# A change to a kernel

A Trainium2 kernel in Tile for eight cores. Each change is traced through the code before it is run; then its result is given, and at the end why.

## The inputs

From the reference program:

~~~python
kernel_name = 'mk_prb_d1_jaxref_r4_ad87c6'
~~~

The reference program's inputs, by name, type and shape, before any split over the cores:

~~~text
L0_attn_x: bfloat16 [2, 2048, 256]
L0_attn_slope_rate: bfloat16 [8, 1, 1]
L0_attn_qkvu_w: bfloat16 [1024, 256]
L0_attn_qkvu_b: bfloat16 [1024]
L0_attn_out_w: bfloat16 [256, 256]
L0_attn_out_b: bfloat16 [256]
L0_attn_theta: bfloat16 [8, 1, 32]
L0_ffn_w_router: bfloat16 [256, 8]
L0_ffn_w1: bfloat16 [8, 256, 1024]
L0_ffn_b1: bfloat16 [8, 1024]
L0_ffn_w2: bfloat16 [8, 1024, 256]
L0_ffn_b2: bfloat16 [8, 256]
~~~

## The kernel

This version passes the check below.

~~~python
import contextlib
import numpy as np
import ml_dtypes
from concourse import bass, mybir
from concourse.libnrt import CoreAddress, get_dma_mask_from_physical, logical_to_physical_core_id
ACT = mybir.ActivationFunctionType
ALU = mybir.AluOpType
AX = mybir.AxisListType
F32 = mybir.dt.float32
BF16 = mybir.dt.bfloat16
F16 = mybir.dt.float16
I32 = mybir.dt.int32
GROUPS = [list(range(8))]
TWO_PI = 6.283185
HALF_PI = 1.5707963
MAGIC = 12582912.0
CAP = 96
CP = CAP + 2
NP = 512 + CAP
def input_shard_spec():
    return {"L0_attn_x": ("core_a", ("core_b", "hbm"), None)}
def _consts():
    p = np.arange(128)
    cb = np.concatenate(
        [
            np.eye(128),
            p[:, None] < p[None, :],
            np.ones((128, 128)),
            p[None, :] >= p[:, None],
            (p[:, None] // 32) == (p[None, :] // 32),
        ],
        axis=1,
    ).astype(ml_dtypes.bfloat16)
    cs = np.zeros((128, 88), np.float32)
    cs[:, 0:8] = np.arange(8)[None, :] - 8
    cs[:, 8:12] = p[:, None] + 128 * np.arange(4)[None, :]
    cs[:, 12:16] = (p[:, None] // 32) == np.arange(4)[None, :]
    e = np.arange(8)
    cs[:, 16:80] = (e[None, :] < e[:, None]).astype(np.float32).reshape(1, 64)
    cs[:, 80:88] = np.arange(8)[None, :]
    cf = np.zeros((8, 128, 17), np.float32)
    for c in range(8):
        cf[c, :, 0] = (c % 4) * 512
        for r in range(8):
            cf[c, :, 1 + r] = (r // 4) == (c // 4)
            cf[c, :, 9 + r] = (r // 4) == (c // 4) and r < c
    return cb, cs, cf.reshape(8 * 128, 17)
def kernel(tc, ins, outs):
    nc = tc.nc
    x = ins["L0_attn_x"]
    out = outs[0]
    cb_np, cs_np, cf_np = _consts()
    cb_d = nc.inline_tensor(cb_np, name="const_bf16")
    cs_d = nc.inline_tensor(cs_np, name="const_f32")
    cf_d = nc.inline_tensor(cf_np, name="const_core")
    with (
        tc.sbuf_pool(name="cst", bufs=1) as cst,
        tc.sbuf_pool(name="wrk", bufs=3) as wrk,
        tc.psum_pool(name="ps", bufs=7) as ps,
        tc.psum_pool(name="acc", bufs=1) as accp,
    ):
        def bank(dtype=F32, cols=512, name="bank"):
            return ps.tile([128, cols], dtype, name=name, tag="bank")
        with tc.manual_schedule(
            engines={mybir.EngineType.PE, mybir.EngineType.Activation, mybir.EngineType.DVE, mybir.EngineType.Pool}
        ):
            posi = cst.tile([128, 512], F32, name="posi")
            nc.gpsimd.iota(posi[:], [[1, 512]], base=0, channel_multiplier=0, allow_small_or_imprecise_dtypes=True)
            warm = cst.tile([128, 512], BF16, name="warm")
            nc.vector.memset(warm[:], 0.0)
            epsb = cst.tile([128, 1], F32, name="epsb")
            nc.vector.memset(epsb[:], 1e-5)
            eps6 = cst.tile([128, 1], F32, name="eps6")
            nc.vector.memset(eps6[:], 1e-6)
            hpi = cst.tile([128, 1], F32, name="hpi")
            nc.vector.memset(hpi[:], HALF_PI)
            x_sb = cst.tile([128, 4, 256], BF16, name="x_sb")
            nc.sync.dma_start(out=x_sb[:], in_=x[0].rearrange("(i p) c -> p i c", p=128))
            pida = nc.scalar.partition_id()
            cf = cst.tile([128, 17], F32, name="cf")
            nc.scalar.dma_start(out=cf[:], in_=cf_d[bass.ds(pida * 128, 128), :])
            theta = cst.tile([128, 2], BF16, name="theta")
            with nc.allow_non_contiguous_dma(reason="256 theta values, one per partition"):
                nc.sync.dma_start(
                    out=theta[:],
                    in_=ins["L0_attn_theta"].rearrange("h o d -> (h o d)").rearrange("(r c) -> c r", c=128),
                )
            cb = cst.tile([128, 640], BF16, name="cb")
            nc.sync.dma_start(out=cb[:], in_=cb_d[:, :])
            wq = cst.tile([128, 8, 256], BF16, name="wq")
            wq_src = ins["L0_attn_qkvu_w"].rearrange("(j p) c -> p j c", p=128)
            nc.sync.dma_start(out=wq[:, 2:6], in_=wq_src[:, 2:6])
            wr = cst.tile([128, 2, 8], BF16, name="wr")
            nc.sync.dma_start(out=wr[:], in_=ins["L0_ffn_w_router"].rearrange("(k p) e -> p k e", p=128))
            dummy = cst.tile([128, 1], F32, name="dummy")
            nc.scalar.activation(dummy[:], epsb[:], ACT.Sqrt)
            nc.sync.dma_start(out=wq[:, 0:2], in_=wq_src[:, 0:2])
            slope = cst.tile([128, 8], BF16, name="slope")
            nc.sync.dma_start(
                out=slope[:], in_=ins["L0_attn_slope_rate"].rearrange("h a b -> (a b) h").to_broadcast([128, 8])
            )
            cs_ = cst.tile([128, 88], F32, name="cs_")
            nc.sync.dma_start(out=cs_[:], in_=cs_d[:, :])
            nc.sync.dma_start(out=wq[:, 6:8], in_=wq_src[:, 6:8])
            rows = cst.tile([88, 128], BF16, name="rows")
            nc.gpsimd.dma_start(out=rows[64:72, :], in_=ins["L0_attn_qkvu_b"].rearrange("(r c) -> r c", c=128))
            nc.gpsimd.dma_start(out=rows[0:64, :], in_=ins["L0_ffn_b1"].rearrange("e (f c) -> (e f) c", c=128))
            nc.gpsimd.dma_start(out=rows[72:88, :], in_=ins["L0_ffn_b2"].rearrange("e (f c) -> (e f) c", c=128))
            queued = []
            def stream(out, in_):
                dma = nc.sync.dma_start(out=out, in_=in_)
                if len(queued) >= 3:
                    tc.add_manual_dep(
                        dma.ins,
                        queued[-3].ins.name,
                        mybir.DependencyInfo(mybir.DependencyClass.Sync, mybir.DependencyReason.DATA),
                        reason="short DMA queue",
                    )
                queued.append(dma)
            w1 = []
            w2 = []
            wo = cst.tile([128, 2, 256], BF16, name="wo")
            bv = cst.tile([128, 256], BF16, name="bv")
            bo = cst.tile([128, 256], BF16, name="bo")
            for e in range(8):
                a = cst.tile([128, 2, 1024], BF16, name=f"w1_{e}")
                stream(out=a[:], in_=ins["L0_ffn_w1"][e].rearrange("(k p) f -> p k f", p=128))
                if e == 0:
                    nc.sync.dma_start(
                        out=bv[:], in_=ins["L0_attn_qkvu_b"][512:768].unsqueeze(0).to_broadcast([128, 256])
                    )
                b = cst.tile([128, 8, 256], BF16, name=f"w2_{e}")
                stream(out=b[:], in_=ins["L0_ffn_w2"][e].rearrange("(k p) c -> p k c", p=128))
                w1.append(a)
                w2.append(b)
                if e == 1:
                    stream(out=wo[:], in_=ins["L0_attn_out_w"].rearrange("(j p) c -> p j c", p=128))
                    nc.sync.dma_start(out=bo[:], in_=ins["L0_attn_out_b"][:].unsqueeze(0).to_broadcast([128, 256]))
            ident = cb[:, 0:128]
            strictu = cb[:, 128:256]
            ones = cb[:, 256:384]
            tri = cb[:, 384:512]
            bd = cb[:, 512:640]
            iota16 = cst.tile([128, 512], F16, name="iota16")
            nc.gpsimd.iota(iota16[:], [[1, 512]], base=0, channel_multiplier=0, allow_small_or_imprecise_dtypes=True)
            ebase = cst.tile([128, 8], F32, name="ebase")
            nc.gpsimd.memset(ebase[:], float(np.float32(np.e)))
            S = accp.tile([128, 4, 128], F32, name="S")
            def warmup(n):
                for _ in range(n):
                    nc.tensor.matmul(
                        S[:].rearrange("p q c -> p (q c)"), warm[:, 0:128], warm[:], start=True, stop=True
                    )
            warmup(6)
            nc.scalar.activation(posi[:], posi[:], ACT.Identity, bias=cf[:, 0:1])
            thp = cst.tile([128, 2], F32, name="thp")
            nc.gpsimd.tensor_scalar(thp[:], theta[:], float(1.0 / (2 * np.pi)), None, ALU.mult)
            us = []
            ts = []
            for a in range(2):
                u = cst.tile([128, 512], F32, name=f"ang_u{a}")
                nc.gpsimd.tensor_scalar(u[:], posi[:], thp[:, a : a + 1], 0.0, ALU.mult, ALU.add)
                us.append(u)
                t = cst.tile([128, 512], F32, name=f"ang_t{a}")
                nc.gpsimd.tensor_scalar(t[:], posi[:], thp[:, a : a + 1], MAGIC, ALU.mult, ALU.add)
                ts.append(t)
            XG = cst.tile([128, 2, NP], BF16, name="XG")
            nc.gpsimd.memset(XG[:, :, 512:NP], 0.0)
            em1 = cst.tile([128, 8], F32, name="em1")
            nc.gpsimd.tensor_tensor(em1[:], ebase[:], slope[:], ALU.pow)
            nc.gpsimd.tensor_scalar(em1[:], em1[:], -1.0, None, ALU.add)
            em1x = cst.tile([128, 2, 4], F32, name="em1x")
            nc.gpsimd.tensor_tensor(
                em1x[:],
                em1[:].rearrange("p (a j) -> p a j", a=2),
                cs_[:, 12:16].unsqueeze(1).to_broadcast([128, 2, 4]),
                ALU.mult,
            )
            maskE = cst.tile([128, 4, 2, 128], BF16, name="maskE")
            def head_mask(h):
                nc.gpsimd.tensor_scalar(maskE[:, h % 4, h // 4, :], tri, em1[:, h : h + 1], None, ALU.mult)
            for h in (0, 4, 1, 5, 2, 6):
                head_mask(h)
            YT = cst.tile([128, 2, NP], BF16, name="YT")
            base = cst.tile([128, 4, 128], BF16, name="base")
            id16 = cst.tile([128, 128], F16, name="id16")
            Sall = cst.tile([128, 8, 128], BF16, name="Sall")
            state_exchange = contextlib.ExitStack()
            cc = state_exchange.enter_context(
                tc.collective(replica_groups=GROUPS, shared_outs=[Sall[:]], sems=1)
            )
            st = cst.tile([128, 4, 6], F32, name="st")
            mv = cst.tile([128, 4, 2], F32, name="mv")
            for i in range(4):
                nc.vector.bn_stats(st[:, i, :], x_sb[:, i, :])
            for i in range(4):
                nc.vector.bn_aggr(mv[:, i, :], st[:, i, :])
            xT = cst.tile([128, 2, 512], BF16, name="xT")
            xTb = []
            for k in range(2):
                b = bank(BF16, 512)
                for i in range(4):
                    nc.tensor.transpose(b[:, i * 128 : (i + 1) * 128], x_sb[:, i, k * 128 : (k + 1) * 128], ident)
                xTb.append(b)
            nc.scalar.copy(xT[:, 0, :], xTb[0][:])
            nc.vector.tensor_copy(xT[:, 1, :], xTb[1][:])
            wT = cst.tile([128, 2, 1024], BF16, name="wT")
            def weight_group(g, eng=None):
                b = bank(BF16, 512)
                for q in range(4):
                    j, k = 2 * g + q % 2, q // 2
                    nc.tensor.transpose(b[:, q * 128 : (q + 1) * 128], wq[:, j, k * 128 : (k + 1) * 128], ident)
                if eng is None:
                    return b
                eng(wT[:, :, g * 256 : (g + 1) * 256], b[:].rearrange("p (k o) -> p k o", k=2))
            warmup(1)
            wg1 = weight_group(1)
            rstd = cst.tile([128, 4], F32, name="rstd")
            nc.scalar.activation(rstd[:], mv[:, :, 1], ACT.Sqrt, bias=epsb[:])
            nc.scalar.activation(dummy[:], epsb[:], ACT.Silu)
            nc.vector.reciprocal(rstd[:], rstd[:])
            lg = bank(F32, 512, name="lg")
            for i in range(4):
                for k in range(2):
                    nc.tensor.matmul(
                        lg[:, i * 8 : (i + 1) * 8], xT[:, k, i * 128 : (i + 1) * 128], wr[:, k, :], start=k == 0, stop=k == 1
                    )
            for k in range(2):
                nc.tensor.matmul(lg[:, 32:40], ones, wr[:, k, :], start=k == 0, stop=k == 1)
            pt = bank(BF16, 128)
            nc.tensor.transpose(pt[:, 0:88], rows[:], ident[0:88, 0:88])
            cols = cst.tile([128, 88], F32, name="cols")
            nc.scalar.copy(cols[:], pt[:, 0:88])
            nc.scalar.copy(wT[:, :, 256:512], wg1[:].rearrange("p (k o) -> p k o", k=2))
            xn = cst.tile([128, 4, 256], BF16, name="xn")
            lgs = cst.tile([128, 8], F32, name="lgs")
            L = cst.tile([128, 4, 8], F32, name="L")
            mx = cst.tile([128, 4], F32, name="mx")
            d = cst.tile([128, 4, 8], F32, name="d")
            eq = cst.tile([128, 4, 8], F32, name="eq")
            sel = cst.tile([128, 4], F32, name="sel")
            mask = cst.tile([128, 4, 8], BF16, name="mask")
            below = cst.tile([128, 4, 8], BF16, name="below")
            eidb = cs_[:, 0:8].unsqueeze(1).to_broadcast([128, 4, 8])
            def normed(i):
                nc.vector.tensor_scalar(
                    xn[:, i, :], x_sb[:, i, :], mv[:, i, 0:1], rstd[:, i : i + 1], ALU.subtract, ALU.mult
                )
            normed(0)
            nc.vector.tensor_copy(lgs[:], lg[:, 32:40])
            normed(1)
            nc.vector.tensor_tensor(
                L[:], lgs[:].unsqueeze(1).to_broadcast([128, 4, 8]), mv[:, :, 0:1].to_broadcast([128, 4, 8]), ALU.mult
            )
            normed(2)
            nc.vector.tensor_tensor(L[:], lg[:, 0:32].rearrange("p (i e) -> p i e", e=8), L[:], ALU.subtract)
            normed(3)
            nc.vector.tensor_reduce(mx[:], L[:], AX.X, ALU.max)
            nc.vector.tensor_tensor(d[:], L[:], mx[:].unsqueeze(2).to_broadcast([128, 4, 8]), ALU.subtract)
            nc.vector.scalar_tensor_tensor(eq[:], d[:], 0.0, eidb, ALU.is_ge, ALU.mult)
            warmup(3)
            xnT = cst.tile([128, 2, 512], BF16, name="xnT")
            xb = [bank(BF16, 512) for k in range(2)]
            for i in range(4):
                for k in range(2):
                    nc.tensor.transpose(xb[k][:, i * 128 : (i + 1) * 128], xn[:, i, k * 128 : (k + 1) * 128], ident)
            nc.vector.tensor_reduce(sel[:], eq[:], AX.X, ALU.min)
            nc.vector.tensor_copy(xnT[:, 0, :], xb[0][:])
            nc.vector.tensor_tensor(mask[:], eidb, sel[:].unsqueeze(2).to_broadcast([128, 4, 8]), ALU.is_equal)
            nc.vector.tensor_tensor(below[:], eidb, sel[:].unsqueeze(2).to_broadcast([128, 4, 8]), ALU.is_gt)
            nc.scalar.copy(xnT[:, 1, :], xb[1][:])
            qT = cst.tile([128, 2, 512], BF16, name="qT")
            kT = cst.tile([128, 2, 512], BF16, name="kT")
            uT = cst.tile([128, 2, 512], BF16, name="uT")
            KR = cst.tile([128, 2, 2, 512], BF16, name="KR")
            QR = cst.tile([128, 2, 2, 512], BF16, name="QR")
            sn = cst.tile([128, 2, 512], BF16, name="sn")
            cs = cst.tile([128, 2, 512], BF16, name="cs")
            V = cst.tile([128, 4, 256], BF16, name="V")
            def project(dst, j, a, func):
                b = bank()
                for k in range(2):
                    nc.tensor.matmul(
                        b[:], wT[:, k, (j + a) * 128 : (j + a + 1) * 128], xnT[:, k, :], start=k == 0, stop=k == 1
                    )
                nc.scalar.activation(dst[:, a, :], b[:], func, bias=cols[:, 64 + j + a : 65 + j + a])
            def reduced(a):
                t = ts[a]
                f = ts[a]
                nc.vector.scalar_tensor_tensor(f[:], t[:], MAGIC, us[a][:], ALU.subtract, ALU.subtract)
                return f
            def sincos(a, f):
                g = us[a]
                if a:
                    nc.vector.tensor_scalar(
                        g[:].bitcast(I32), f[:].bitcast(I32), 0x7FFFFFFF, None, ALU.bitwise_and
                    )
                nc.scalar.activation(sn[:, a, :], f[:], ACT.Sin, scale=TWO_PI)
                if not a:
                    nc.scalar.activation(g[:], f[:], ACT.Abs)
                nc.scalar.activation(cs[:, a, :], g[:], ACT.Sin, bias=hpi[:], scale=-TWO_PI)
            def vbank(i2):
                b = bank()
                for i in range(2):
                    for k in range(2):
                        nc.tensor.matmul(
                            b[:, i * 256 : (i + 1) * 256],
                            xnT[:, k, (2 * i2 + i) * 128 : (2 * i2 + i + 1) * 128],
                            wT[:, k, 512:768],
                            start=k == 0,
                            stop=k == 1,
                        )
                return b
            def vout(i2, b):
                nc.vector.tensor_tensor(
                    V[:, 2 * i2 : 2 * i2 + 2, :],
                    b[:].rearrange("p (i c) -> p i c", i=2),
                    bv[:].unsqueeze(1).to_broadcast([128, 2, 256]),
                    ALU.add,
                )
            def rotate(dst, src, a, s, eng=None):
                (eng or nc.vector).tensor_tensor(dst[:, a, s, :], src[:, a, :], (sn if s else cs)[:, a, :], ALU.mult)
            warmup(1)
            project(kT, 2, 0, ACT.Silu)
            rk = bank(F32, 512, name="rk")
            for jj in range(4):
                nc.tensor.matmul(rk[:, 32:40], ones, below[:, jj, :], start=jj == 0, stop=jj == 3)
            for jj in range(4):
                nc.tensor.matmul(
                    rk[:, 0:32],
                    ones,
                    below[:, jj, :].unsqueeze(1).to_broadcast([128, 4, 8]),
                    start=jj == 0,
                    stop=False,
                    skip_group_check=True,
                )
            for i in range(4):
                for jj in range(i + 1):
                    nc.tensor.matmul(
                        rk[:, i * 8 : (i + 1) * 8],
                        strictu if jj == i else ones,
                        mask[:, jj, :],
                        start=False,
                        stop=jj == i,
                        skip_group_check=True,
                    )
            project(kT, 2, 1, ACT.Silu)
            weight_group(0, nc.scalar.copy)
            f0 = reduced(0)
            rm = cst.tile([128, 4, 8], F32, name="rm")
            nc.vector.tensor_tensor(rm[:], rk[:, 0:32].rearrange("p (i e) -> p i e", e=8), mask[:], ALU.mult)
            slot = cst.tile([128, 4], F32, name="slot")
            nc.vector.tensor_reduce(slot[:], rm[:], AX.X, ALU.add)
            offi = cst.tile([128, 8], I32, name="offi")
            nc.vector.tensor_copy(offi[:], rk[:, 32:40])
            G = cst.tile([128, 4, 512], BF16, name="G")
            for i in range(4):
                nc.vector.tensor_scalar(G[:, i, :], iota16[:], slot[:, i : i + 1], None, ALU.is_equal)
            weight_group(2, nc.scalar.copy)
            sincos(0, f0)
            f1 = reduced(1)
            xgb = [bank(name=f"xg{k}") for k in range(2)]
            for i in range(4):
                for k in range(2):
                    nc.tensor.matmul(
                        xgb[k][:], xn[:, i, k * 128 : (k + 1) * 128], G[:, i, :], start=i == 0, stop=i == 3
                    )
            nc.vector.tensor_copy(XG[:, 0, 0:512], xgb[0][:])
            nc.scalar.copy(XG[:, 1, 0:512], xgb[1][:])
            v0 = vbank(0)
            project(qT, 0, 0, ACT.Silu)
            project(qT, 0, 1, ACT.Silu)
            sincos(1, f1)
            v1 = vbank(1)
            em1p = cst.tile([128, 2], F32, name="em1p")
            nc.vector.tensor_reduce(em1p[:], em1x[:], AX.X, ALU.add)
            for s in (1, 0):
                rotate(KR, kT, 0, s)
            vout(0, v0)
            slot16 = cst.tile([128, 4], F16, name="slot16")
            nc.vector.tensor_copy(slot16[:], slot[:])
            negb = cst.tile([128, 64], F32, name="negb")
            nc.vector.tensor_scalar(negb[:], cols[:, 0:64], -1.0, None, ALU.mult)
            hTb = []
            for r in range(3):
                t = cst.tile([128, 8, CP], BF16, name=f"hT{r}")
                nc.vector.memset(t[:, :, CAP : CAP + 1], 0.0)
                hTb.append(t)
            XE = []
            offr = {}
            def window_at(e):
                offr[e] = nc.values_load(
                    offi[0:1, e : e + 1],
                    engines=[mybir.EngineType.Pool],
                    min_val=0,
                    max_val=512,
                    skip_runtime_bounds_check_because="a prefix sum of the counts of 512 tokens",
                )
            def window(e):
                t = cst.tile([128, 2, CAP], BF16, name=f"XE{e}")
                nc.gpsimd.tensor_copy(t[:], XG[:, :, bass.ds(offr[e], CAP)])
                XE.append(t)
            def layer1(e):
                hT = hTb[e % 3]
                for g in range(2):
                    hb = bank(cols=4 * CAP)
                    for f in range(4):
                        ft = g * 4 + f
                        for k in range(2):
                            nc.tensor.matmul(
                                hb[:, f * CAP : (f + 1) * CAP],
                                w1[e][:, k, ft * 128 : (ft + 1) * 128],
                                XE[e][:, k, :],
                                start=k == 0,
                                stop=k == 1,
                            )
                    if g == 0:
                        for f in range(4):
                            nc.scalar.activation(
                                hT[:, f, 0:CAP],
                                hb[:, f * CAP : (f + 1) * CAP],
                                ACT.Relu,
                                bias=cols[:, e * 8 + f : e * 8 + f + 1],
                            )
                    else:
                        nc.vector.tensor_copy(hT[:, 4:8, CAP], cols[:, e * 8 + 4 : e * 8 + 8])
                        nc.vector.tensor_tensor(
                            hT[:, 4:8, 0:CAP],
                            hb[:].rearrange("p (f n) -> p f n", f=4),
                            negb[:, e * 8 + 4 : e * 8 + 8].unsqueeze(2).to_broadcast([128, 4, CAP]),
                            ALU.max,
                        )
            yes = []
            def layer2(e, on_act=False):
                hT = hTb[e % 3]
                yb = bank(cols=2 * CP, name="yb")
                for c in range(2):
                    for ft in range(8):
                        nc.tensor.matmul(
                            yb[:, c * CP : c * CP + CAP + 1],
                            w2[e][:, ft, c * 128 : (c + 1) * 128],
                            hT[:, ft, 0 : CAP + 1],
                            start=ft == 0,
                            stop=ft == 7,
                        )
                yv = yb[:].rearrange("p (c n) -> p c n", c=2)
                yc = wrk.tile([128, 2], F32, name="yc", bufs=2)
                nc.vector.tensor_tensor(yc[:], yv[:, :, CAP], cols[:, 72 + 2 * e : 74 + 2 * e], ALU.add)
                last = e == 7
                if last:
                    place = nc.values_load(
                        offi[0:1, e : e + 1],
                        engines=[mybir.EngineType.DVE],
                        min_val=0,
                        max_val=512,
                        skip_runtime_bounds_check_because="a prefix sum of the counts of 512 tokens",
                    )
                    dst = YT[:, :, bass.ds(place, CAP)]
                else:
                    ye = cst.tile([128, 2, CAP], BF16, name=f"ye{e}")
                    dst = ye[:]
                    yes.append(ye)
                if on_act:
                    for c in range(2):
                        nc.scalar.activation(dst[:, c, :], yv[:, c, 0:CAP], ACT.Identity, bias=yc[:, c : c + 1])
                else:
                    nc.vector.tensor_tensor(
                        dst, yv[:, :, 0:CAP], yc[:].unsqueeze(2).to_broadcast([128, 2, CAP]), ALU.add
                    )
            def place_rows(e):
                nc.gpsimd.tensor_copy(YT[:, :, bass.ds(offr[e], CAP)], yes[e][:])
            for e in range(4):
                window_at(e)
            for e in range(3):
                window(e)
            bdm = cst.tile([128, 2, 128], BF16, name="bdm")
            for a in range(2):
                nc.gpsimd.tensor_scalar(bdm[:, a, :], bd, em1p[:, a : a + 1], None, ALU.mult)
            window(3)
            for e in range(4, 8):
                window_at(e)
                window(e)
            for h in (3, 7):
                head_mask(h)
            for s in (1, 0):
                rotate(QR, qT, 1, s, nc.gpsimd)
            nc.gpsimd.memset(base[:], 0.0)
            nc.gpsimd.tensor_copy(id16[:], ident)
            kt = cst.tile([128, 4, 4, 128], BF16, name="kt")
            def ktrans(i, eng):
                b = bank(BF16, 512)
                for q in range(4):
                    nc.tensor.transpose(b[:, q * 128 : (q + 1) * 128], KR[:, q // 2, q % 2, i * 128 : (i + 1) * 128], ident)
                eng(kt[:, i].rearrange("p q c -> p (q c)"), b[:])
            Ac = cst.tile([128, 3, 4, 128], BF16, name="Ac")
            def state_step(i):
                for q in range(4):
                    nc.tensor.matmul(
                        S[:, q, :],
                        kt[:, i, q, :],
                        V[:, i, (q // 2) * 128 : (q // 2) * 128 + 128],
                        start=i == 0 and q == 0,
                        stop=True,
                        skip_group_check=True,
                    )
                if i < 3:
                    nc.vector.tensor_tensor(
                        Ac[:, i].rearrange("p (a s) c -> p a s c", a=2),
                        S[:].rearrange("p (a s) c -> p a s c", a=2),
                        bdm[:].unsqueeze(2).to_broadcast([128, 2, 2, 128]),
                        ALU.mult,
                    )
            layer1(0)
            for s in (1, 0):
                rotate(KR, kT, 1, s)
            vout(1, v1)
            layer1(1)
            ktrans(0, nc.scalar.copy)
            ktrans(1, nc.scalar.copy)
            layer2(0)
            ktrans(2, nc.scalar.copy)
            ktrans(3, nc.scalar.copy)
            state_step(0)
            layer1(2)
            state_step(1)
            layer2(1, True)
            state_step(2)
            layer1(3)
            state_step(3)
            Sm = cst.tile([128, 4, 32], BF16, name="Sm")
            for j in range(4):
                nc.vector.tensor_copy(
                    Sm[32 * j : 32 * j + 32], S[32 * j : 32 * j + 32, :, 32 * j : 32 * j + 32]
                )
            for s in (1, 0):
                rotate(QR, qT, 0, s)
            (recv,) = cc.sems
            inc = cc.remote_dma_broadcast_einops(
                Sall[:], Sm[:].rearrange("p q c -> p (q c)"), remote_sem=recv, repeat="R p f -> S p R f"
            )
            nc.gpsimd.tensor_tensor(d[:], d[:], rstd[:].unsqueeze(2).to_broadcast([128, 4, 8]), ALU.mult)
            xo = cst.tile([128, 4, 256], F32, name="xo")
            for i in range(4):
                nc.gpsimd.tensor_tensor(xo[:, i, :], x_sb[:, i, :], bo[:], ALU.add)
            Em = cst.tile([128, 4, 4, 2, 128], BF16, name="Em")
            def energies(c2):
                eb = [bank(name=f"eb{j}") for j in range(4)]
                for c in range(2):
                    for a in range(2):
                        for s in range(2):
                            for j in range(4):
                                i = 2 * c2 + c
                                sl = slice(i * 128, (i + 1) * 128)
                                pp = slice(32 * j, 32 * j + 32)
                                o = (c * 2 + a) * 128
                                nc.tensor.matmul(
                                    eb[j][:, o : o + 128], KR[pp, a, s, sl], QR[pp, a, s, sl], start=s == 0, stop=s == 1
                                )
                for j in range(4):
                    nc.vector.tensor_tensor(
                        Em[:, j, 2 * c2 : 2 * c2 + 2],
                        eb[j][:].rearrange("p (c a n) -> p c a n", c=2, a=2),
                        maskE[:, j].unsqueeze(1).to_broadcast([128, 2, 2, 128]),
                        ALU.mult,
                    )
            sr = bank(F32, 512, name="sr")
            for i in range(4):
                nc.tensor.matmul(
                    sr[:, i * 128 : (i + 1) * 128],
                    slot16[:, i : i + 1].to_broadcast([128, 128]),
                    id16[:],
                    start=True,
                    stop=True,
                )
            srow = cst.tile([128, 512], F16, name="srow")
            nc.scalar.copy(srow[:], sr[:])
            weight_group(3, nc.scalar.copy)
            layer2(2, True)
            energies(0)
            th = cst.tile([128, 4, 8], F32, name="th")
            woT = cst.tile([128, 2, 256], BF16, name="woT")
            b = bank(BF16, 512)
            for q in range(4):
                j, k = q % 2, q // 2
                nc.tensor.transpose(b[:, q * 128 : (q + 1) * 128], wo[:, j, k * 128 : (k + 1) * 128], ident)
            nc.scalar.copy(woT[:], b[:].rearrange("p (k o) -> p k o", k=2))
            layer1(4)
            project(uT, 6, 0, ACT.Identity)
            project(uT, 6, 1, ACT.Identity)
            layer2(3, True)
            nc.scalar.activation(th[:], d[:], ACT.Tanh, scale=0.5)
            energies(1)
            cc.wait_inc(recv, inc, acquire=[Sall[:]])
            state_exchange.close()
            mine = [cst.tile([128, 256], BF16, name=f"mine{i}") for i in range(4)]
            every = [cst.tile([128, 8, 256], BF16, name=f"every{i}") for i in range(4)]
            out_exchange = contextlib.ExitStack()
            cc = out_exchange.enter_context(
                tc.collective(replica_groups=GROUPS, shared_outs=[t[:] for t in every], sems=4)
            )
            coef = cst.tile([128, 8, 2], F32, name="coef")
            nc.gpsimd.tensor_tensor(
                coef[:],
                cf[:, 9:17].unsqueeze(2).to_broadcast([128, 8, 2]),
                em1p[:].unsqueeze(1).to_broadcast([128, 8, 2]),
                ALU.mult,
            )
            nc.gpsimd.tensor_tensor(coef[:], coef[:], cf[:, 1:9].unsqueeze(2).to_broadcast([128, 8, 2]), ALU.add)
            prod = cst.tile([128, 8, 4, 32], F32, name="prod")
            nc.gpsimd.tensor_tensor(
                prod[:].rearrange("p r (a s) c -> p (r a) (s c)", a=2),
                Sall[:].rearrange("p r (a f) -> p (r a) f", a=2),
                coef[:].rearrange("p r a -> p (r a)").unsqueeze(2).to_broadcast([128, 16, 64]),
                ALU.mult,
            )
            layer1(5)
            bs = cst.tile([128, 128], F32, name="bs")
            nc.vector.tensor_reduce(bs[:], prod[:].rearrange("p r q c -> p (q c) r"), AX.X, ALU.add)
            for j in range(4):
                nc.gpsimd.tensor_copy(
                    base[32 * j : 32 * j + 32, :, 32 * j : 32 * j + 32],
                    bs[32 * j : 32 * j + 32].rearrange("p (q c) -> p q c", q=4),
                )
            layer2(4, True)
            for e in range(5):
                place_rows(e)
            GT = cst.tile([128, 4, 512], BF16, name="GT")
            for s in range(4):
                nc.vector.tensor_scalar(GT[:, s, :], srow[:], cs_[:, 8 + s : 9 + s], None, ALU.is_equal)
            for i in range(3):
                nc.vector.tensor_tensor(Ac[:, i], Ac[:, i], base[:], ALU.add)
            yT = cst.tile([128, 4, 2, 128], BF16, name="yT")
            sq = cst.tile([128, 4, 2, 128], BF16, name="sq")
            ra = cst.tile([128, 4], F32, name="ra")
            t1 = cst.tile([128, 4, 256], F32, name="t1")
            def attention(i):
                sl = slice(i * 128, (i + 1) * 128)
                ob = bank(cols=256, name="ob")
                before = Ac[:, i - 1] if i else base
                for a in range(2):
                    oa = ob[:, a * 128 : (a + 1) * 128]
                    for j in range(4):
                        nc.tensor.matmul(
                            ob[32 * j : 32 * j + 32, a * 128 : (a + 1) * 128],
                            V[:, i, a * 128 + 32 * j : a * 128 + 32 * j + 32],
                            Em[:, j, i, a, :],
                            start=a == 0,
                            stop=True,
                            skip_group_check=True,
                        )
                    for s in range(2):
                        nc.tensor.matmul(
                            oa, before[:, a * 2 + s, :], QR[:, a, s, sl], start=False, stop=True, skip_group_check=True
                        )
                ov = ob[:].rearrange("p (a n) -> p a n", a=2)
                nc.scalar.activation(sq[:, i], ov, ACT.Square)
                nc.vector.tensor_tensor(yT[:, i], ov, uT[:, :, sl], ALU.mult)
            def project_out(i):
                pb = bank(name="pb")
                for a in range(2):
                    nc.tensor.matmul(pb[:, 256:257], sq[:, i, a, :], ones[:, 0:1], start=a == 0, stop=a == 1)
                for a in range(2):
                    nc.tensor.matmul(pb[:, 0:256], yT[:, i, a, :], woT[:, a, :], start=a == 0, stop=a == 1)
                return pb
            def residual(i, pb):
                nc.scalar.activation(ra[:, i : i + 1], pb[:, 256:257], ACT.Sqrt, bias=eps6[:], scale=1.0 / 256)
                nc.vector.reciprocal(ra[:, i : i + 1], ra[:, i : i + 1])
                nc.vector.scalar_tensor_tensor(
                    t1[:, i, :], pb[:, 0:256], ra[:, i : i + 1], xo[:, i, :], ALU.mult, ALU.add
                )
            layer1(6)
            layer2(5, True)
            place_rows(5)
            nc.scalar.activation(dummy[:], epsb[:], ACT.Sqrt)
            layer1(7)
            attention(0)
            attention(1)
            layer2(6, True)
            place_rows(6)
            den = cst.tile([128, 4, 8], F32, name="den")
            nc.vector.tensor_scalar(den[:], th[:], -1.0, 1.0, ALU.mult, ALU.add)
            nc.vector.reciprocal(den[:], den[:])
            nc.vector.scalar_tensor_tensor(th[:], th[:], 1.0, den[:], ALU.add, ALU.mult)
            gate = cst.tile([128, 4], F32, name="gate")
            nc.vector.tensor_reduce(gate[:], th[:], AX.X, ALU.add)
            nc.vector.reciprocal(gate[:], gate[:])
            pb0 = project_out(0)
            layer2(7)
            residual(0, pb0)
            pb1 = project_out(1)
            attention(2)
            Y = cst.tile([128, 4, 256], BF16, name="Y")
            for s in range(4):
                b = bank(BF16, 256)
                for c in range(2):
                    nc.tensor.transpose(b[:, c * 128 : (c + 1) * 128], YT[:, c, s * 128 : (s + 1) * 128], ident)
                (nc.scalar.copy if s % 2 else nc.vector.tensor_copy)(Y[:, s, :], b[:])
            def finish(i):
                mo = bank(name="mo")
                for s in range(4):
                    nc.tensor.matmul(
                        mo[:, 0:256], GT[:, s, i * 128 : (i + 1) * 128], Y[:, s, :], start=s == 0, stop=s == 3
                    )
                nc.vector.scalar_tensor_tensor(
                    mine[i][:], mo[:, 0:256], gate[:, i : i + 1], t1[:, i, :], ALU.mult, ALU.add
                )
            finish(0)
            residual(1, pb1)
            attention(3)
            finish(1)
            pb2 = project_out(2)
            residual(2, pb2)
            finish(2)
            pb3 = project_out(3)
            residual(3, pb3)
            finish(3)
            with out_exchange:
                for arm in tc.SwitchCoreId([mybir.EngineType.Pool], n=256):
                    rank = arm.logical % 8
                    node4 = arm.node_id_4
                    me = logical_to_physical_core_id(arm.logical, node4)
                    others = [logical_to_physical_core_id(arm.logical - rank + r, node4) for r in range(8)]
                    masks = [get_dma_mask_from_physical(p, others[0]) for p in others]
                    if rank == 0:
                        cc.wait_entry_barrier(synchronizes=[t[:] for t in every])
                        for i in range(4):
                            cc.wait_inc(
                                cc.sems[i], sum(bin(m).count("1") for m in masks[1:]), acquire=[every[i][:]]
                            )
                    else:
                        to = CoreAddress.from_physical(others[0])
                        for i in range(4):
                            cc.remote_dma(
                                every[i][:, rank, :],
                                mine[i][:],
                                remote_sem=cc.sems[i],
                                pid=to.pnc,
                                routing_id=to.rid,
                                dma_engine_mask=masks[rank],
                            )
            pid = nc.sync.partition_id()
            ov = out.rearrange("b n c -> (b n) c").rearrange("(r i p) c -> p i r c", r=8, i=4)
            with tc.If(pid == 0):
                for i in range(4):
                    nc.sync.dma_start(out=ov[:, i, 0], in_=mine[i][:])
                    if i:
                        nc.sync.dma_start(out=ov[:, i - 1, 1:8], in_=every[i - 1][:, 1:8, :])
                nc.sync.dma_start(out=ov[:, 3, 1:8], in_=every[3][:, 1:8, :])
~~~

## The check

Each version is built for the chip and then run in the instruction-level simulator with its race detector on. The run must end, and the outputs must be finite and agree with the reference within bounds. A version can fail by a data race, a semaphore race, a deadlock, NaN or inf, wrong values, a read of memory that it has not written, or a refusal by the build. The simulator fills memory that was never written with NaN and refuses most reads of bytes that still belong to an earlier tile. Tile gives a tile its slot at its first write; tiles of one tag take their slots in the order in which the code first writes them, while other ready work may be reordered; a deadlock over slots is found when the kernel is built. The race detector takes semaphore waits and drains, with what follows from them, as order. Queue order serves between TensorE's matmuls and transposes, except in the row-tile case below; on another engine it does not order a compute instruction's write after an earlier compute instruction's read, whatever the distance. It also counts as data races, when nothing orders them, two engines on one PSUM bank and 32-partition quadrant, reads included; two matmuls from different row tiles of one tiling mode into one bank and quadrant; and two Pool instructions in which different Q7 cores both read or both write the same 16 partitions, the cores being counted from each operand's start partition. A wait on an engine's compute instruction covers its earlier compute instructions. Most reads of SBUF or PSUM bytes last written under another tensor's name are refused, padding included.

## Change 1, to the kernel above

~~~diff
--- before.py
+++ after.py
@@ -179,7 +179,7 @@
             maskE = cst.tile([128, 4, 2, 128], BF16, name="maskE")
             def head_mask(h):
                 nc.gpsimd.tensor_scalar(maskE[:, h % 4, h // 4, :], tri, em1[:, h : h + 1], None, ALU.mult)
-            for h in (0, 4, 1, 5, 2, 6):
+            for h in (0, 4, 1):
                 head_mask(h)
             YT = cst.tile([128, 2, NP], BF16, name="YT")
             base = cst.tile([128, 4, 128], BF16, name="base")
@@ -265,9 +265,9 @@
                 for k in range(2):
                     nc.tensor.transpose(xb[k][:, i * 128 : (i + 1) * 128], xn[:, i, k * 128 : (k + 1) * 128], ident)
             nc.vector.tensor_reduce(sel[:], eq[:], AX.X, ALU.min)
-            nc.vector.tensor_copy(xnT[:, 0, :], xb[0][:])
             nc.vector.tensor_tensor(mask[:], eidb, sel[:].unsqueeze(2).to_broadcast([128, 4, 8]), ALU.is_equal)
             nc.vector.tensor_tensor(below[:], eidb, sel[:].unsqueeze(2).to_broadcast([128, 4, 8]), ALU.is_gt)
+            nc.vector.tensor_copy(xnT[:, 0, :], xb[0][:])
             nc.scalar.copy(xnT[:, 1, :], xb[1][:])
             qT = cst.tile([128, 2, 512], BF16, name="qT")
             kT = cst.tile([128, 2, 512], BF16, name="kT")
@@ -289,16 +289,10 @@
                 f = ts[a]
                 nc.vector.scalar_tensor_tensor(f[:], t[:], MAGIC, us[a][:], ALU.subtract, ALU.subtract)
                 return f
-            def sincos(a, f):
-                g = us[a]
-                if a:
-                    nc.vector.tensor_scalar(
-                        g[:].bitcast(I32), f[:].bitcast(I32), 0x7FFFFFFF, None, ALU.bitwise_and
-                    )
-                nc.scalar.activation(sn[:, a, :], f[:], ACT.Sin, scale=TWO_PI)
-                if not a:
-                    nc.scalar.activation(g[:], f[:], ACT.Abs)
-                nc.scalar.activation(cs[:, a, :], g[:], ACT.Sin, bias=hpi[:], scale=-TWO_PI)
+            def magnitude(a, f):
+                nc.vector.tensor_scalar(us[a][:].bitcast(I32), f[:].bitcast(I32), 0x7FFFFFFF, None, ALU.bitwise_and)
+            def cosine(a):
+                nc.scalar.activation(cs[:, a, :], us[a][:], ACT.Sin, bias=hpi[:], scale=-TWO_PI)
             def vbank(i2):
                 b = bank()
                 for i in range(2):
@@ -320,8 +314,6 @@
                 )
             def rotate(dst, src, a, s, eng=None):
                 (eng or nc.vector).tensor_tensor(dst[:, a, s, :], src[:, a, :], (sn if s else cs)[:, a, :], ALU.mult)
-            warmup(1)
-            project(kT, 2, 0, ACT.Silu)
             rk = bank(F32, 512, name="rk")
             for jj in range(4):
                 nc.tensor.matmul(rk[:, 32:40], ones, below[:, jj, :], start=jj == 0, stop=jj == 3)
@@ -344,9 +336,10 @@
                         stop=jj == i,
                         skip_group_check=True,
                     )
+            f0 = reduced(0)
+            project(kT, 2, 0, ACT.Silu)
+            nc.scalar.activation(sn[:, 0, :], f0[:], ACT.Sin, scale=TWO_PI)
             project(kT, 2, 1, ACT.Silu)
-            weight_group(0, nc.scalar.copy)
-            f0 = reduced(0)
             rm = cst.tile([128, 4, 8], F32, name="rm")
             nc.vector.tensor_tensor(rm[:], rk[:, 0:32].rearrange("p (i e) -> p i e", e=8), mask[:], ALU.mult)
             slot = cst.tile([128, 4], F32, name="slot")
@@ -357,8 +350,7 @@
             for i in range(4):
                 nc.vector.tensor_scalar(G[:, i, :], iota16[:], slot[:, i : i + 1], None, ALU.is_equal)
             weight_group(2, nc.scalar.copy)
-            sincos(0, f0)
-            f1 = reduced(1)
+            magnitude(0, f0)
             xgb = [bank(name=f"xg{k}") for k in range(2)]
             for i in range(4):
                 for k in range(2):
@@ -367,16 +359,15 @@
                     )
             nc.vector.tensor_copy(XG[:, 0, 0:512], xgb[0][:])
             nc.scalar.copy(XG[:, 1, 0:512], xgb[1][:])
+            f1 = reduced(1)
+            magnitude(1, f1)
             v0 = vbank(0)
-            project(qT, 0, 0, ACT.Silu)
-            project(qT, 0, 1, ACT.Silu)
-            sincos(1, f1)
+            cosine(0)
             v1 = vbank(1)
             em1p = cst.tile([128, 2], F32, name="em1p")
             nc.vector.tensor_reduce(em1p[:], em1x[:], AX.X, ALU.add)
             for s in (1, 0):
                 rotate(KR, kT, 0, s)
-            vout(0, v0)
             slot16 = cst.tile([128, 4], F16, name="slot16")
             nc.vector.tensor_copy(slot16[:], slot[:])
             negb = cst.tile([128, 64], F32, name="negb")
@@ -400,7 +391,7 @@
                 t = cst.tile([128, 2, CAP], BF16, name=f"XE{e}")
                 nc.gpsimd.tensor_copy(t[:], XG[:, :, bass.ds(offr[e], CAP)])
                 XE.append(t)
-            def layer1(e):
+            def layer1(e, all_act=False):
                 hT = hTb[e % 3]
                 for g in range(2):
                     hb = bank(cols=4 * CAP)
@@ -414,13 +405,16 @@
                                 start=k == 0,
                                 stop=k == 1,
                             )
-                    if g == 0:
+                    if g == 0 or all_act:
+                        if g:
+                            nc.vector.memset(hT[:, 4:8, CAP : CAP + 1], 0.0)
                         for f in range(4):
+                            ft = g * 4 + f
                             nc.scalar.activation(
-                                hT[:, f, 0:CAP],
+                                hT[:, ft, 0:CAP],
                                 hb[:, f * CAP : (f + 1) * CAP],
                                 ACT.Relu,
-                                bias=cols[:, e * 8 + f : e * 8 + f + 1],
+                                bias=cols[:, e * 8 + ft : e * 8 + ft + 1],
                             )
                     else:
                         nc.vector.tensor_copy(hT[:, 4:8, CAP], cols[:, e * 8 + 4 : e * 8 + 8])
@@ -480,12 +474,8 @@
             for e in range(4, 8):
                 window_at(e)
                 window(e)
-            for h in (3, 7):
+            for h in (5, 2, 6, 3, 7):
                 head_mask(h)
-            for s in (1, 0):
-                rotate(QR, qT, 1, s, nc.gpsimd)
-            nc.gpsimd.memset(base[:], 0.0)
-            nc.gpsimd.tensor_copy(id16[:], ident)
             kt = cst.tile([128, 4, 4, 128], BF16, name="kt")
             def ktrans(i, eng):
                 b = bank(BF16, 512)
@@ -511,10 +501,20 @@
                         ALU.mult,
                     )
             layer1(0)
+            nc.scalar.activation(sn[:, 1, :], f1[:], ACT.Sin, scale=TWO_PI)
+            cosine(1)
+            vout(0, v0)
             for s in (1, 0):
                 rotate(KR, kT, 1, s)
+            layer1(1)
             vout(1, v1)
-            layer1(1)
+            weight_group(0, nc.scalar.copy)
+            project(qT, 0, 0, ACT.Silu)
+            project(qT, 0, 1, ACT.Silu)
+            for s in (1, 0):
+                rotate(QR, qT, 1, s, nc.gpsimd)
+            nc.gpsimd.memset(base[:], 0.0)
+            nc.gpsimd.tensor_copy(id16[:], ident)
             ktrans(0, nc.scalar.copy)
             ktrans(1, nc.scalar.copy)
             layer2(0)
@@ -613,7 +613,8 @@
                 coef[:].rearrange("p r a -> p (r a)").unsqueeze(2).to_broadcast([128, 16, 64]),
                 ALU.mult,
             )
-            layer1(5)
+            layer1(5, True)
+            nc.scalar.activation(dummy[:], epsb[:], ACT.Sqrt)
             bs = cst.tile([128, 128], F32, name="bs")
             nc.vector.tensor_reduce(bs[:], prod[:].rearrange("p r q c -> p (q c) r"), AX.X, ALU.add)
             for j in range(4):
@@ -624,16 +625,13 @@
             layer2(4, True)
             for e in range(5):
                 place_rows(e)
-            GT = cst.tile([128, 4, 512], BF16, name="GT")
-            for s in range(4):
-                nc.vector.tensor_scalar(GT[:, s, :], srow[:], cs_[:, 8 + s : 9 + s], None, ALU.is_equal)
             for i in range(3):
                 nc.vector.tensor_tensor(Ac[:, i], Ac[:, i], base[:], ALU.add)
             yT = cst.tile([128, 4, 2, 128], BF16, name="yT")
             sq = cst.tile([128, 4, 2, 128], BF16, name="sq")
             ra = cst.tile([128, 4], F32, name="ra")
             t1 = cst.tile([128, 4, 256], F32, name="t1")
-            def attention(i):
+            def attention(i, out=True):
                 sl = slice(i * 128, (i + 1) * 128)
                 ob = bank(cols=256, name="ob")
                 before = Ac[:, i - 1] if i else base
@@ -652,6 +650,11 @@
                         nc.tensor.matmul(
                             oa, before[:, a * 2 + s, :], QR[:, a, s, sl], start=False, stop=True, skip_group_check=True
                         )
+                if out:
+                    weighted(i, ob)
+                return ob
+            def weighted(i, ob):
+                sl = slice(i * 128, (i + 1) * 128)
                 ov = ob[:].rearrange("p (a n) -> p a n", a=2)
                 nc.scalar.activation(sq[:, i], ov, ACT.Square)
                 nc.vector.tensor_tensor(yT[:, i], ov, uT[:, :, sl], ALU.mult)
@@ -671,10 +674,12 @@
             layer1(6)
             layer2(5, True)
             place_rows(5)
-            nc.scalar.activation(dummy[:], epsb[:], ACT.Sqrt)
             layer1(7)
             attention(0)
             attention(1)
+            GT = cst.tile([128, 4, 512], BF16, name="GT")
+            for s in range(4):
+                nc.vector.tensor_scalar(GT[:, s, :], srow[:], cs_[:, 8 + s : 9 + s], None, ALU.is_equal)
             layer2(6, True)
             place_rows(6)
             den = cst.tile([128, 4, 8], F32, name="den")
@@ -687,8 +692,7 @@
             pb0 = project_out(0)
             layer2(7)
             residual(0, pb0)
-            pb1 = project_out(1)
-            attention(2)
+            ob2 = attention(2, False)
             Y = cst.tile([128, 4, 256], BF16, name="Y")
             for s in range(4):
                 b = bank(BF16, 256)
@@ -704,6 +708,8 @@
                 nc.vector.scalar_tensor_tensor(
                     mine[i][:], mo[:, 0:256], gate[:, i : i + 1], t1[:, i, :], ALU.mult, ALU.add
                 )
+            pb1 = project_out(1)
+            weighted(2, ob2)
             finish(0)
             residual(1, pb1)
             attention(3)
~~~

### Trace

1. The diff in order:
- Early `head_mask` keeps h = 0, 4, 1. The others go later in the Pool stream (`maskE`).
- The DVE copy of `xb[0]` into `xnT[:, 0]` moves after `mask` and `below`.
- `sincos` is split into `magnitude` (DVE, `us[a]`) and `cosine` (ACT, `cs`), with the sine inline.
- A `warmup(1)` goes. `rk` matmuls precede the kT projections, and `reduced(0)` moves up.
- `weight_group(0)` and both qT projections move after `layer1(1)`.
- `reduced(1)`, `magnitude(1)` and `cosine(0)` are placed around `vbank`. `vout(0)` and `vout(1)` move past `layer1(0)` and `layer1(1)`.
- `layer1` gains `all_act`, used for e = 5.
- The Pool rotation of `QR`, `base` memset and `id16` copy move down.
- The dummy Sqrt moves up and `GT` moves down.
- `attention` is split from `weighted`. `ob2` stays open over the Y transposes, and `project_out(1)` moves after them.

2. Masks: do all eight slices of `maskE` exist before `energies(0)`? Early: 0, 4, 1. Late: 5, 2, 6, 3, 7. The union is 0..7, and the late loop is in program order before `energies(0)`. Their inputs `tri` and `em1` are old. `em1` is written on Pool long before, and partitions start at 0 on every operand, so each Q7 core keeps its own 16 partitions.

3. Reordered DVE copy: `xnT[:, 0]` is first read by `project(kT, 2, 0)`, which comes later. `rk` reads only `ones`, `strictu`, `below` and `mask`, all written by DVE before it. No backward dependency arises.

4. Angles, a = 0: `f0 = reduced(0)` reads `ts[0]` and `us[0]` from Pool and overwrites `ts[0]`. `magnitude(0, f0)` then overwrites `us[0]`, which `reduced(0)` had read on the same queue. Is that write after read ordered? `magnitude` also reads `f0`, the output of `reduced(0)`. The Trainium skill's Vector page says a same-engine read-after-write needs a semaphore; Tile emits that wait, and a wait on the instruction covers its read too. For a = 1 the sequence is the same. `us[0]` is no longer touched by an ACT Abs, and clearing the sign bit of f gives the same |f|. With |f| at most 0.5, the cosine argument runs from π/2 down to about −π/2, so values match the old ones.

5. Who writes `sn` and `cs` before each rotate? `sn[:, 0]` comes between the kT projections and `cosine(0)` after `vbank(0)`; `rotate(KR, kT, 0, s)` follows both. `sn[:, 1]` and `cosine(1)` follow `layer1(0)`, and `rotate(KR, kT, 1, s)` follows them. `QR` for a = 1 on Pool follows both `project(qT, ...)` calls; `QR` for a = 0 comes after `state_step(3)`. All are written before read.

6. Weights: kT uses `wT` columns 256:512 (group 1, copied early). `vbank` uses 512:768, from `weight_group(2)` ahead of it. qT uses 0:256, from `weight_group(0)`, now immediately ahead of the projections. uT uses group 3, unchanged.

7. Bank slots, seven in tag "bank", one per tile. The engines run in written order, so a cycle needs a new tile whose slot is held by a tile with its last reader further on. First stretch: `xgb` two tiles read at once; v0, v1 open; `layer1(0)` adds two, giving at most 4 open. `vout(0)` releases v0; `layer1(1)` adds two beside v1; `vout(1)` releases v1. Even strictly rotating slots are safe: from v0, tiles v1, hb, hb come before `vout(0)`; from v1 four tiles come before `vout(1)`. Both counts are below seven.

8. Second stretch: `pb0` is opened before `layer2(7)` and read by `residual(0, pb0)` after it, with only yb between. Then ob2, four Y banks and pb1 are opened before `weighted(2, ob2)`: six tiles counting ob2. The next, mo of `finish(0)`, is the seventh and its alloc comes after `weighted`. pb1 is read by `residual(1, pb1)` after one mo. The limit is not reached.

9. Early stretch: `rk` is opened, then kT's two banks, then `rm` and `offi` read rk before `weight_group(2)`. That is 3 open. The `lg` readers precede all of it, so no slot is held forward.

10. PSUM flags: the removed `warmup(1)` wrote only S. `state_step(0)` at q = 0 has `start=True`, which the Trainium skill's PSUM page says clears bits for the whole bank over the written quadrants, so S begins afresh. `rk`'s flag order is untouched. ob2 stays complete while other banks are written. ACT's Square and DVE's multiply both read ob2's bank; Tile serializes a same-bank pair of two engines.

11. `layer1(5, True)`: hT is `hTb[2]`, last used by e = 2. Its column CAP in rows 4:8 held biases from e = 2. The added `nc.vector.memset(hT[:, 4:8, CAP : CAP + 1], 0.0)` clears it. Rows 0:4 still hold zero from the first memset. ACT writes relu(h + b) for ft = 0..7 with bias column 40 + ft, at most 47, within 64. `layer2(5)` then gets yc = 0 + b2, and y = W2·relu(h + b) + b2. In the old form max(h, −b) plus the b column gave the same sum. `layer2(2)`'s reads precede `layer1(5)` in order, and tile tracking makes both writers wait. e = 8 does not exist, so no later expert inherits the zeros.

12. Pool moves: the memset of `base` at partitions 0:128 and the later copies into `base[32 * j : ...]` for j = 1, 2, 3 use different Q7 cores on the same partitions. Are they ordered? The copies read `bs`, made by DVE from `prod`, which Pool writes after the memset; the wait chain Pool to DVE to Pool covers the earlier memset. `id16` is ready before `sr`.

13. Remaining places: `GT` is written from `srow` before `finish(0)`. The dummy Sqrt changes only the time of a table load. `project_out(1)` reads `sq[:, 1]` and `yT[:, 1]` from `attention(1)`; `weighted(2, ob2)` precedes `project_out(2)`. No caller of `sincos` remains, and the parameter `out` is local to `attention`. No tile is added to SBUF, and exchange lines are unchanged.

14. Weighing: every moved read has its writer earlier, and no bank is held across a seventh allocation. The riskiest new access is `layer1(5, True)` with stale column CAP, closed by the memset in the g = 1 branch. Next is ob2 across five allocations, closed by `weighted(2, ob2)` before `finish(0)`. The forecast is a pass.

Verdict before the run: it passes the check (chance of passing: 93 in 100).

### Result

The version passed the check.

## Why change 1 passed

A near version read memory that it had not written, or went out of bounds:

~~~text
concourse.bass_interp.WorkerFailure: Worker process crashed during simulation: 1 (exit code 1), 2 (exit code 1), 3 (exit code 1), 4 (exit code 1), 5 (exit code 1), 6 (exit code 1), 7 (exit code 1), 8 (exit code 1)
Worker 1 raised RuntimeError: Attempt to read data for sbuf tensor qT_310 (id: 71) accessed memory that's uninitialized
(The other workers' errors are in this exception's `raised`, and on stderr.)
~~~

From that version to this one:

~~~diff
--- before.py
+++ after.py
@@ -477,8 +477,4 @@
             for h in (5, 2, 6, 3, 7):
                 head_mask(h)
-            for s in (1, 0):
-                rotate(QR, qT, 1, s, nc.gpsimd)
-            nc.gpsimd.memset(base[:], 0.0)
-            nc.gpsimd.tensor_copy(id16[:], ident)
             kt = cst.tile([128, 4, 4, 128], BF16, name="kt")
             def ktrans(i, eng):
@@ -516,4 +512,8 @@
             project(qT, 0, 0, ACT.Silu)
             project(qT, 0, 1, ACT.Silu)
+            for s in (1, 0):
+                rotate(QR, qT, 1, s, nc.gpsimd)
+            nc.gpsimd.memset(base[:], 0.0)
+            nc.gpsimd.tensor_copy(id16[:], ident)
             ktrans(0, nc.scalar.copy)
             ktrans(1, nc.scalar.copy)
~~~

The easiest place to break was the Pool rotation of `QR` for a = 1. `rotate(QR, qT, 1, s, nc.gpsimd)` reads `qT[:, 1, :]`, and the only writer of those bytes is `project(qT, 0, 1, ACT.Silu)`. Change 1 moved both qT projections from before the windows to after `layer1(1)`, so every reader had to stand past them too. Here it did: the Pool rotation stands directly after the two projections, and the `QR` rotation for a = 0 comes after `state_step(3)`.

The near version left the rotation after the `head_mask` loop, ahead of the projections. Tile takes dependencies from program order, so a read written before its writer gets no wait on it. The message names `qT_310` as uninitialized, which fits that rotation; the message does not name the instruction, but the lines that differ contain no other reader of `qT`. In the kernel before the change the projections preceded the rotation, which protected it. That same early rotation would also have read `sn[:, 1]` and `cs[:, 1]` before `cosine(1)`; the run stopped at `qT`.

The rule comes from the check's text (memory never written may as a rule not be read) and the near version's message.

On a chip. No chip run of this version is shown, and a pass in the simulator leaves that open.

The trace in hindsight. The forecast was right. Step 5 decided it: "`QR` for a = 1 on Pool follows both `project(qT, ...)` calls", which is what the near version lacked. Step 12's `base` and `id16` come out as stated.

Step 3 has one false detail: "all written by DVE before it" holds for `below` and `mask`, but `ones` and `strictu` are slices of `cb`, which a DMA fills. Its conclusion stands, since that DMA also comes earlier in the code.

Step 8's count holds: ob2, four Y banks and pb1 are six tiles, and `weighted(2, ob2)` comes before mo of `finish(0)`, the seventh. The pass settles the slot doubts of steps 7 to 9 for the build.

To carry over. When a change moves a tile's writer later in program order, list every reader of those bytes on every engine, including Pool side work, and check that each stands after the writer's new place.
